# A change to a kernel

A Trainium2 kernel in raw Bass. Each change is traced through the code before it is run; then its result is given, and at the end why.

## The inputs

From the reference program:

~~~python
kernel_name = 'mk_xattn_seq_d2_seqx_r4_78b9ad'
~~~

The reference program's inputs, by name, type and shape:

~~~text
x: float32 [16, 128, 512]
ctx_2048: float32 [16, 128, 512]
L0_xattn_ln1_w: float32 [512]
L0_xattn_ln1_b: float32 [512]
L0_xattn_ln2_w: float32 [512]
L0_xattn_ln2_b: float32 [512]
L0_xattn_maa_x: float32 [512]
L0_xattn_maa_w1: float32 [512, 160]
L0_xattn_maa_w2: float32 [5, 32, 512]
L0_xattn_maa_stack: float32 [5, 512]
L0_xattn_time_decay: float32 [512]
L0_xattn_decay_w1: float32 [512, 64]
L0_xattn_decay_w2: float32 [64, 512]
L0_xattn_faaaa: float32 [32, 16]
L0_xattn_Wr: float32 [512, 512]
L0_xattn_Wk: float32 [512, 512]
L0_xattn_Wv: float32 [512, 512]
L0_xattn_Wg: float32 [512, 512]
L0_xattn_Wo: float32 [512, 512]
L0_xattn_gn_w: float32 [512]
L0_xattn_gn_b: float32 [512]
L0_xattn_ffn_maa_k: float32 [512]
L0_xattn_ffn_maa_r: float32 [512]
L0_xattn_ffn_Wk: float32 [512, 512]
L0_xattn_ffn_Wr: float32 [512, 512]
L0_xattn_ffn_Wv: float32 [512, 512]
L1_xattn_ln1_scale: float32 [512]
L1_xattn_ln1_offset: float32 [512]
L1_xattn_wq1: float32 [512, 2048]
L1_xattn_bq1: float32 [2048]
L1_xattn_wk1: float32 [512, 2048]
L1_xattn_bk1: float32 [2048]
L1_xattn_wv1: float32 [512, 2048]
L1_xattn_bv1: float32 [2048]
L1_xattn_wo1: float32 [2048, 512]
L1_xattn_bo1: float32 [512]
L1_xattn_bias_k1: float32 [1, 1, 16, 128]
L1_xattn_bias_v1: float32 [1, 1, 16, 128]
L1_xattn_ln2_scale: float32 [512]
L1_xattn_ln2_offset: float32 [512]
L1_xattn_wq2: float32 [512, 2048]
L1_xattn_bq2: float32 [2048]
L1_xattn_wk2: float32 [512, 2048]
L1_xattn_bk2: float32 [2048]
L1_xattn_wv2: float32 [512, 2048]
L1_xattn_bv2: float32 [2048]
L1_xattn_wo2: float32 [2048, 512]
L1_xattn_bo2: float32 [512]
L1_xattn_bias_k2: float32 [1, 1, 16, 128]
L1_xattn_bias_v2: float32 [1, 1, 16, 128]
L1_xattn_ln_mlp_scale: float32 [512]
L1_xattn_ln_mlp_offset: float32 [512]
L1_xattn_w_fc1: float32 [512, 2048]
L1_xattn_b_fc1: float32 [2048]
L1_xattn_w_fc2: float32 [2048, 512]
L1_xattn_b_fc2: float32 [512]
~~~

## The kernel

This version passes the check below. Parts that the changes do not touch are left out, as marked.

~~~python
from contextlib import ExitStack
import numpy as np
import concourse.bass as bass
from concourse import mybir
ALU = mybir.AluOpType
ACT = mybir.ActivationFunctionType
AX = mybir.AxisListType.X
F32 = mybir.dt.float32
FR = mybir.dt.float32r
P = 128
B, L, E = 16, 128, 512
EC = E // P
NQ = B // 4
QT = 4 * L
HS = 16
EPS = 1e-5
NH, KD = 16, 128
F = 2048
SCALE = float(KD) ** -0.5
LORA = 32
# ... lines 21 to 24 left out
NV = len(VEC_NAMES) * EC
class Steps:
    def __init__(self, engine, sem, base=0):
        self.engine, self.sem, self.base, self.n = engine, sem, base, 0
# ... lines 29 to 42 left out
        ins = v.bn_aggr(mv[:, b, :], stats[:, b, :])
# ... lines 44 to 51 left out
def time_mix(nc, io, x2):
    J = 6
    MIX = [None, 1, 3, 0, 2, 4]
    HALVES = 32
    with ExitStack() as ctx:
        def sb(n, s, d=F32):
            return ctx.enter_context(nc.sbuf_tensor("tm_" + n, s, d))
        def ps(n, s):
            return ctx.enter_context(nc.psum_tensor("tm_" + n, s, F32))
        def sem(n):
            return ctx.enter_context(nc.semaphore("tm_" + n))
        vec = sb("vec", [P, NV])
        ident = sb("ident", [P, P])
        head_sum = sb("head_sum", [P, P])
        head_mean = sb("head_mean", [P, P])
        head_mean4 = sb("head_mean4", [P, 32])
        unpack = sb("unpack", [P, EC, P])
        pick_k = sb("pick_k", [P, P + HS - 1])
        spread_v = sb("spread_v", [P, HS, P], FR)
        prev = sb("prev", [P, EC, B])
        eps = sb("eps", [P, 1])
        w_hi = sb("w_hi", [P, 5, EC, E], FR)
        w_lo = sb("w_lo", [P, 5, EC, E], FR)
        lora1 = (sb("lora1_hi", [P, EC, 160], FR), sb("lora1_lo", [P, EC, 160], FR))
        dec1 = (sb("dec1_hi", [P, EC, 64], FR), sb("dec1_lo", [P, EC, 64], FR))
        lora2 = sb("lora2", [P, E])
        lora2e = sb("lora2e", [LORA, E])
        dec2 = sb("dec2", [64, E])
        xq = sb("xq", [P, 4, E])
        stats = sb("stats", [P, 4, 6])
        mv = sb("mv", [P, 4, 2])
        std = sb("std", [P, 4])
        rstd = sb("rstd", [P, 4])
        s0 = sb("s0", [P, EC, HS, 4])
        xn = sb("xn", [P, EC, 4, L + 1])
        sx = sb("sx", [P, EC, QT])
        xf = sb("xf", [P, EC, QT])
        x_hi = sb("x_hi", [P, EC, QT], FR)
        x_lo = sb("x_lo", [P, EC, QT], FR)
        h5 = sb("h5", [P, QT])
        h5e = sb("h5e", [LORA, QT])
# ... lines 93 to 95 left out
        rr = sb("rr", [P, EC, QT])
# ... lines 97 to 102 left out
        first_in, const_in, small_in = sem("first_in"), sem("const_in"), sem("small_in")
        rr_in, gg_in, w_hi_ready, w_ready = sem("rr_in"), sem("gg_in"), sem("w_hi_ready"), sem("w_ready")
        x_in, s0_in, res_in, x2_out, quad_done = sem("x_in"), sem("s0_in"), sem("res_in"), sem("x2_out"), sem("quad_done")
# ... lines 106 to 122 left out
        prod = [sx[:, 0:2, :], sx[:, 2:4, :], xf[:, 0:2, :], xf[:, 2:4, :]]
        wo_bank = [mx[0], mx[1], pj[0], pj[1]]
        raw_spread = rr[:].rearrange("p a b -> p (a b)")
        raw_lora1 = sx[:, 0:2, :].rearrange("p a b -> p (a b)")[:, 0:640].rearrange("p (c m) -> p c m", c=EC)
        raw_dec1 = sx[:, 2, 0:256].rearrange("p (c m) -> p c m", c=EC)
        DVE_STEPS = 4 + 8 + 3
        FIRST = (("vec", vec), ("ident", ident), ("prev1", prev))
# ... lines 130 to 145 left out
        def _(sp):
            sp.dma_start(xq[:], io["x"][0:4].rearrange("b t e -> t b e")).then_inc(x_in, 16)
            for name, tile in FIRST:
                sp.dma_start(tile[:], io[name]).then_inc(first_in, 16)
            sp.dma_start(raw_lora1, io["lora1"]).then_inc(small_in, 16)
            sp.dma_start(raw_dec1, io["dec1"]).then_inc(small_in, 16)
            sp.dma_start(lora2[:], io["lora2"][0:P, :]).then_inc(const_in, 16)
            sp.dma_start(lora2e[:], io["lora2"][P:160, :]).then_inc(const_in, 16)
            for name, tile in CONSTS:
                sp.dma_start(tile[:], io[name]).then_inc(const_in, 16)
            sp.dma_start(rr[:], io["l0w"][0]).then_inc(rr_in, 16)
            sp.dma_start(gg[:], io["l0w"][1]).then_inc(gg_in, 16)
            sp.wait_ge(w_ready, 3)
            sp.dma_start(raw_spread, io["spread_v"]).then_inc(rr_in, 16)
            for j in range(2, 5):
                sp.wait_ge(w_ready, 2 + j)
                sp.dma_start(gg[:], io["l0w"][j]).then_inc(gg_in, 16)
            def quad(q, last):
                if not isinstance(q, int) or q > 0:
                    sp.wait_ge(scanned, q * (2 * HALVES))
                sp.dma_start(s0[:], io["s0"][bass.ds(q, 1)].rearrange("a p c d b -> (a p) c d b")).then_inc(s0_in, 16)
# ... lines 167 to 175 stand in the diff
            quad(NQ - 1, True)
            sp.wait_ge(x2_out, NQ * 16 + 16)
        @block.gpsimd
        def _(gp):
            gp.memset(eps[:], EPS).then_inc(ready, 1)
            gp.memset(wd[:], 0.0).then_inc(ready, 1)
            gp.memset(kk[:, :, :, 0:1], 1.0).then_inc(ready, 1)
            gp.memset(vv[:, :, :, 0:1], 0.0).then_inc(ready, 1)
            gp.memset(h5e[0:1, 0:1], 0.0).then_inc(x2_out, 16)
            with gp.Fori(0, NQ) as q:
                for t in range(HALVES):
                    if t >= 4:
                        gp.wait_ge(rs_used, q * HALVES + (t - 3))
                    gp.wait_ge(scanned, q * (2 * HALVES) + 2 * (t + 1))
                    g = t // 8
                    gp.tensor_tensor(prod[t % 4], state[t % 2], rr[:, g:g + 1, :].broadcast_to([P, 2, QT]), ALU.mult).then_inc(rs_ready, 1)
        @block.scalar
        def _(act):
            def split_w(j):
                if j == 0:
                    act.wait_ge(rr_in, 16)
                    raw = rr
                else:
                    act.wait_ge(gg_in, j * 16)
                    raw = gg
                act.activation(w_hi[:, j], raw[:], ACT.Copy).then_inc(w_hi_ready, 1)
            def roots(q):
                act.wait_ge(stats_ready, q + 1)
                act.activation(std[:, :], mv[:, :, 1], ACT.Sqrt, bias=eps[:]).then_inc(std_ready, 1)
            def quad(q, first):
                def hi(j, c):
                    act.wait_ge(xf_ready, q * (4 * J) + (4 * j + c + 1))
                    if j > 0:
                        x_used_wait(act, q, j - 1, c)
                    act.activation(x_hi[:, c, :], xf[:, c, :], ACT.Copy).then_inc(hi_ready, 1)
                def decay(f):
                    act.wait_ge(pj_full, q * 7 + (3 + f + 1))
                    if f > 0:
                        act.wait_ge(ew_ready, q * 4 + f)
                    col = VEC["time_decay"] + f
                    act.activation(ew[:], pj[(3 + f) % 2][:], ACT.Exp, bias=vec[:, col:col + 1]).then_inc(pj_free, 1)
# ... lines 217 to 222 stand in the diff
                            ins = act.activation(rr[:, f, :], vb[:, f, :], ACT.Copy)
                        elif j == 3:
                            ins = act.activation(kk[:, f, :, 1:L + 1], quad3(vb[:, f, :]), ACT.Copy)
                        elif j == 4:
                            ins = act.activation(vv[:, f, :, 1:L + 1], quad3(vb[:, f, :]), ACT.Copy)
                        else:
                            ins = act.activation(gg[:, f, :], vb[:, f, :], ACT.Silu)
                        ins.then_inc(f_free, 1)
                for c in range(EC):
                    act.wait_ge(xnT_full, q * 4 + (c + 1))
                    act.activation(xn[:, c, :, 1:L + 1], quad3(vb[:, c, :]), ACT.Identity,
                                   bias=vec[:, VEC["ln1_b"] + c:VEC["ln1_b"] + c + 1],
                                   scale=vec[:, VEC["ln1_w"] + c:VEC["ln1_w"] + c + 1]).then_inc(xn_ready, 1)
                for c in range(EC):
                    hi(0, c)
                for k, tile in ((0, h5), (1, h5e)):
# ... lines 239 to 290 left out
            quad(0, True)
            with act.Fori(1, NQ) as q:
                quad(q, False)
        @block.vector
        def _(v):
            def split_w(j):
                v.wait_ge(w_hi_ready, 3 if j == 0 else 4 + j)
                v.tensor_tensor(w_lo[:, j], (gg if j else rr)[:], w_hi[:, j], ALU.subtract).then_inc(w_ready, 1)
            def norm(q):
                def link(ins):
                    ins.then_inc(ln_step, 1)
                    v.wait_ge(ln_step, q + 1)
                v.wait_ge(x_in, q * 16 + 16)
                layernorm_dve(v, xq, xf, stats, mv, std, rstd, bn_done, stats_ready, std_ready, xn0_ready, q, link)
            def quad(q, first):
                steps = Steps(v, dve_step, q * DVE_STEPS)
# ... lines 307 to 313 stand in the diff
                    if c == 0:
                        v.wait_ge(xnT_full, q * 4 + 4)
                    m = VEC["maa_x"] + c
                    v.scalar_tensor_tensor(out=quad3(xf[:, c, :]), in0=quad3(sx[:, c, :]), scalar=vec[:, m:m + 1],
                                           in1=xn[:, c, :, 1:L + 1], op0=ALU.mult, op1=ALU.add).then_inc(xf_ready, 1)
                def lo(j, c):
                    v.wait_ge(hi_ready, q * (4 * J) + (4 * j + c + 1))
                    v.tensor_tensor(x_lo[:, c, :], xf[:, c, :], x_hi[:, c, :], ALU.subtract).then_inc(split_ready, 1)
                for c in range(EC):
                    lo(0, c)
                for j in range(1, J):
                    for c in range(EC):
                        s = VEC["stack%d" % MIX[j]] + c
                        n = (j - 1) * 4 + c
                        v.wait_ge(split_ready, q * (4 * J) + (4 * (j - 1) + c + 1))
                        v.wait_ge(mx_full, q * 20 + (n + 1))
                        v.scalar_tensor_tensor(out=xf[:, c, :], in0=mx[n % 2][:], scalar=vec[:, s:s + 1],
                                               in1=sx[:, c, :], op0=ALU.add, op1=ALU.mult).then_inc(mx_free, 1)
# ... lines 332 to 334 left out
                        v.tensor_tensor(quad3(xf[:, c, :]), quad3(xf[:, c, :]), xn[:, c, :, 1:L + 1], ALU.add).then_inc(xf_ready, 1)
# ... lines 336 to 339 left out
                for c in range(EC):
                    u = VEC["faaaa"] + c
                    v.scalar_tensor_tensor(out=quad3(sx[:, c, :]), in0=quad3(rr[:, c, :]), scalar=vec[:, u:u + 1],
# ... lines 343 to 351 left out
                def add_bonus(g):
                    v.wait_ge(acc_full, q * 4 + (g + 1))
                    v.tensor_tensor(vv[:, g, :, 1:L + 1], quad3(mx[g % 2][:]), vv[:, g, :, 1:L + 1], ALU.add).then_inc(att_ready, 1)
                for t in range(HALVES):
# ... lines 356 to 363 left out
                    for d in range(2):
                        v.tensor_tensor_scan(state[t % 2][:, d, :], wd[:, g].rearrange("p b t -> p (b t)"), pair[:, d, :], 0.0,
                                             ALU.mult, ALU.add).then_inc(scanned, 1)
# ... lines 367 to 372 left out
                    v.tensor_tensor(vv[:, c, :, 1:L + 1], vv[:, c, :, 1:L + 1], quad3(pj[c % 2][:]), ALU.subtract).then_inc(cent_ready, 1)
                v.wait_ge(gstd_ready, q + 1)
                v.reciprocal(ew[:], ew[:]).then_inc(grstd_ready, 1)
                for c in range(EC):
                    v.wait_ge(unpacked, q * 4 + (c + 1))
                    link(v.tensor_tensor(quad3(xf[:, c, :]), vv[:, c, :, 1:L + 1], quad3(vb[:, c, :]), ALU.mult))
                    w, b_ = VEC["gn_w"] + c, VEC["gn_b"] + c
                    link(v.tensor_scalar(xf[:, c, :], xf[:, c, :], vec[:, w:w + 1], vec[:, b_:b_ + 1], ALU.mult, ALU.add))
                    v.tensor_tensor(xf[:, c, :], xf[:, c, :], gg[:, c, :], ALU.mult).then_inc(y_ready, 1)
                    if c > 0:
                        v.wait_ge(y_hi_ready, q * 4 + c)
                        v.tensor_tensor(x_lo[:, c - 1, :], xf[:, c - 1, :], x_hi[:, c - 1, :], ALU.subtract).then_inc(y_split_ready, 1)
                v.wait_ge(y_hi_ready, q * 4 + EC)
                v.tensor_tensor(x_lo[:, EC - 1, :], xf[:, EC - 1, :], x_hi[:, EC - 1, :], ALU.subtract).then_inc(y_split_ready, 1)
                v.wait_ge(y_split_ready, q * 4 + EC)
                norm(q + 1)
# ... lines 389 to 395 stand in the diff
                assert steps.n == DVE_STEPS
            v.wait_ge(ready, 4)
            norm(0)
            v.wait_ge(w_hi_ready, 2)
            v.tensor_tensor(lora1[1][:], raw_lora1, lora1[0][:], ALU.subtract).then_inc(w_ready, 1)
            v.tensor_tensor(dec1[1][:], raw_dec1, dec1[0][:], ALU.subtract).then_inc(w_ready, 1)
            split_w(0)
            v.wait_ge(first_in, 16 * len(FIRST))
            v.wait_ge(w_ready, 3)
            quad(0, True)
            with v.Fori(1, NQ) as q:
                quad(q, False)
        @block.tensor
        def _(pe):
            def quad(q, first):
                def mix(j, c):
# ... lines 412 to 418 left out
                    else:
                        lhs, rhs = lora2e[:, c * P:(c + 1) * P], h5e[:]
# ... lines 421 to 450 left out
                for b in range(4):
                    pe.wait_ge(xn0_ready, q * 4 + (b + 1))
                    for c in range(EC):
                        ins = pe.transpose(vb[:, c, b * P:(b + 1) * P], xf[:, b, c * P:(c + 1) * P], ident[:])
                        if b == 3:
                            ins.then_inc(xnT_full, 1)
                if first:
                    pe.wait_ge(const_in, N_CONST)
# ... lines 459 to 480 left out
                for c in range(EC):
# ... lines 482 to 486 left out
                    pe.matmul(pj[c % 2][:], head_sum[:], sx[:, c, :], start=True, stop=True).then_inc(bonus_full, 1)
# ... lines 488 to 534 left out
                for c in range(EC):
                    pe.wait_ge(y_split_ready, q * 4 + (c + 1))
                    for b in range(4):
                        ins = mm3(pe, wo_bank[b][:], (x_hi[:, c, b * P:(b + 1) * P], x_lo[:, c, b * P:(b + 1) * P]),
# ... lines 539 to 545 left out
def channel_mix(nc, io, x2, x3):
    with ExitStack() as ctx:
        def sb(n, s, d=F32):
            return ctx.enter_context(nc.sbuf_tensor("cm_" + n, s, d))
        def ps(n, s):
            return ctx.enter_context(nc.psum_tensor("cm_" + n, s, F32))
        def sem(n):
            return ctx.enter_context(nc.semaphore("cm_" + n))
        vec = sb("vec", [P, NV])
        ident = sb("ident", [P, P])
        prev = sb("prev", [P, EC, B])
        eps = sb("eps", [P, 1])
        rest = sb("rest", [1, 1])
# ... lines 559 to 568 left out
        sx = sb("sx", [P, EC, QT])
# ... lines 570 to 579 left out
        const_in, w_in, w_hi_ready, w_ready = sem("const_in"), [sem("w_in%d" % j) for j in range(3)], sem("w_hi_ready"), sem("w_ready")
        x_in, res_in, x3_out, added, ready = sem("x_in"), sem("res_in"), sem("x3_out"), sem("added"), sem("ready")
# ... lines 582 to 590 left out
        def _(sp):
            sp.dma_start(xq[:], x2[0:4].rearrange("b t e -> t b e")).then_inc(x_in, 16)
            for tile, name in ((vec, "vec"), (ident, "ident"), (prev, "prev0")):
                sp.dma_start(tile[:], io[name]).then_inc(const_in, 16)
            for j in range(3):
                sp.dma_start(raw[j][:], io["l0w"][5 + j]).then_inc(w_in[j], 16)
            def load_and_store(q, more):
                if more:
                    sp.wait_ge(xn0_ready, q * 4 + 4)
                    sp.dma_start(xq[:], x2[bass.ds(q * 4 + 4, 4)].rearrange("b t e -> t b e")).then_inc(x_in, 16)
                sp.wait_ge(x3_out, q * 16 + 16)
                sp.dma_start(xres[:], x2[bass.ds(q * 4, 4)].rearrange("b t e -> t b e")).then_inc(res_in, 16)
                sp.wait_ge(added, q * 4 + 4)
                sp.dma_start(x3[bass.ds(q * 4, 4)].rearrange("b t e -> t b e"), xres[:]).then_inc(x3_out, 16)
# ... lines 605 to 609 left out
        def _(gp):
            gp.memset(eps[:], EPS).then_inc(ready, 1)
            gp.memset(rest[:], 0.0).then_inc(x3_out, 16)
        @block.scalar
        def _(act):
# ... lines 615 to 620 left out
            def normalised(q):
                act.wait_ge(xnT_full, q + 1)
                for c in range(EC):
                    act.activation(xn[:, c, :, 1:L + 1], tr[:, c, :].rearrange("p (b t) -> p b t", b=4), ACT.Identity,
                                   bias=vec[:, VEC["ln2_b"] + c:VEC["ln2_b"] + c + 1],
                                   scale=vec[:, VEC["ln2_w"] + c:VEC["ln2_w"] + c + 1]).then_inc(xn_ready, 1)
# ... lines 627 to 644 left out
            act.wait_ge(const_in, 48)
# ... lines 646 to 661 left out
        def _(v):
# ... lines 663 to 673 left out
            def shift(q):
                v.tensor_copy(xn[:, :, :, 0], prev[:, :, bass.ds(q * 4, 4)]).then_inc(prev_ready, 1)
                v.wait_ge(prev_ready, q + 1)
                for c in range(EC):
                    v.wait_ge(xn_ready, q * 4 + (c + 1))
                    v.tensor_tensor(sx[:, c, :].rearrange("p (b t) -> p b t", b=4), xn[:, c, :, 0:L],
                                    xn[:, c, :, 1:L + 1], ALU.subtract).then_inc(sx_ready, 1)
            def mix(q, j, name):
                for c in range(EC):
                    v.wait_ge(sx_ready, q * 4 + (c + 1))
                    m = VEC[name] + c
                    v.scalar_tensor_tensor(out=xf[j][:, c, :].rearrange("p (b t) -> p b t", b=4),
                                           in0=sx[:, c, :].rearrange("p (b t) -> p b t", b=4), scalar=vec[:, m:m + 1],
                                           in1=xn[:, c, :, 1:L + 1], op0=ALU.mult, op1=ALU.add).then_inc(xf_ready, 1)
# ... lines 688 to 697 left out
            def add(q):
                v.wait_ge(res_in, q * 16 + 16)
                for b in range(4):
# ... lines 701 to 704 left out
                    v.tensor_tensor(xres[:, b, :], xres[:, b, :], gy[:, b, :], ALU.add).then_inc(added, 1)
# ... lines 706 to 708 left out
            v.wait_ge(const_in, 48)
# ... lines 710 to 714 left out
            with v.Fori(0, NQ - 1) as q:
# ... lines 716 to 723 left out
                add(q)
            square(NQ - 1)
            add(NQ - 1)
        @block.tensor
        def _(pe):
            def transpose(q):
                for b in range(4):
                    pe.wait_ge(xn0_ready, q * 4 + (b + 1))
                    for c in range(EC):
                        ins = pe.transpose(tr[:, c, b * P:(b + 1) * P], lnx[:, b, c * P:(c + 1) * P], ident[:])
# ... lines 734 to 759 left out
            pe.wait_ge(const_in, 48)
# ... lines 761 to 773 left out
def cross_attend(nc, io, x3, out):
# ... lines 775 to 785 left out
    with ExitStack() as ctx:
        def sb(n, s, d=F32):
            return ctx.enter_context(nc.sbuf_tensor("ca_" + n, s, d))
        def two(n, s):
            return (sb(n + "_hi", s, FR), sb(n + "_lo", s, FR))
        def sem(n):
            return ctx.enter_context(nc.semaphore("ca_" + n))
        vec = sb("vec", [P, NV])
        hv = sb("hv", [P, 11 * NH])
        ident = sb("ident", [P, P])
        eps = sb("eps", [P, 1])
        bo = sb("bo", [P, 3, E])
# ... lines 798 to 801 left out
        lt = sb("lt", [P, 4, E])
        lh = sb("lh", [P, EC, QT])
# ... lines 804 to 807 left out
        sq, sk, sv = sb("sq", [P, EC, 256]), sb("sk", [P, EC, 256]), sb("sv", [P, EC, 256])
        so = sb("so", [P, 2, E])
        gelu = sk[:].rearrange("p (k a) m -> p k (a m)", k=2)
        wq, wk, wv = two("wq", [P, EC, 256]), two("wk", [P, EC, 256]), two("wv", [P, EC, 256])
# ... lines 812 to 817 left out
        cT = [two("ct%d" % i, [P, QT]) for i in range(2)]
        mxs = [sb("mx%d" % i, [P, 4]) for i in range(2)]
        nbs = [sb("nb%d" % i, [P, 4]) for i in range(2)]
        sms = [sb("sm%d" % i, [P, 4]) for i in range(2)]
        rss = [sb("rs%d" % i, [P, 4]) for i in range(2)]
        pb = sb("pb", [P, HT, NH])
        dbias = sb("dbias", [P, NH, NH])
        db = two("db", [P, 2, NH])
        bvs = sb("bvs", [NH, E])
        pbT = sb("pbT", [NH, HT * L])
        ps = ctx.enter_context(nc.psum_tensor("ca_ps", [P, 8, QT], F32))
        const_in, ready, bk_hi, bk_split = sem("const_in"), sem("ready"), sem("bk_hi"), sem("bk_split")
        x_in, c_in, out_done = [[sem("%s%d" % (n, quad)) for quad in range(2)] for n in ("x_in", "c_in", "out_done")]
        c_hi, c_split = sem("c_hi"), sem("c_split")
        wq_in, wk_in, wv_in, wo_in = sem("wq_in"), sem("wk_in"), sem("wv_in"), sem("wo_in")
        wq_hi, wk_hi, wv_hi, wo_hi = sem("wq_hi"), sem("wk_hi"), sem("wv_hi"), sem("wo_hi")
# ... lines 834 to 840 stand in the diff
        rs_done, norm_done = sem("rs_done"), sem("norm_done")
        tr_full, pt_hi, pt_split = sem("tr_full"), sem("pt_hi"), sem("pt_split")
        pv_full, ct_hi, ct_split = sem("pv_full"), sem("ct_hi"), sem("ct_split")
        act_waited = sem("act_waited")
        db_hi, db_ready, bvs_ready = sem("db_hi"), sem("db_ready"), sem("bvs_ready")
        fc1_full, gelu_ready, u_hi, u_split = sem("fc1_full"), sem("gelu_ready"), sem("u_hi"), sem("u_split")
        class Slot:
            def __init__(self, h, st, g, quad, proj=True, attn=True):
                self.h, self.st, self.g, self.quad, self.proj, self.attn = h, st, g, quad, proj, attn
                s = g * 2 + quad
                self.s = s
                self.n = h * 32 + (st * 16 + s)
                self.gu = g if quad else g - 1
                self.qu = 1 - quad
                self.ring = h * HALF + (st * STAGE + s * 10 - (4 if attn else 0))
                self.projected = self.ring - (0 if isinstance(g, int) and s <= 1 else 4)
# ... lines 857 to 875 left out
                self.u = pT if quad == 0 else cT
                self.u_last = cT if quad == 0 else pT
        def mlp_slots(engine, h, slot, second_norm, next_ctx):
            slot(MlpSlot(h, 0, 0, outp=False))
            second_norm()
            slot(MlpSlot(h, 0, 1))
            next_ctx(0)
            with engine.Fori(1, G) as g:
                slot(MlpSlot(h, g, 0))
                slot(MlpSlot(h, g, 1))
            next_ctx(1)
            slot(MlpSlot(h, G, 0, proj=False))
        def wait_apart(act):
            act.sem_inc(act_waited, 1)
        def head_col(st, kind, g, hd):
            return hv[:, bass.ds(g * 2 + ((st * 5 + HV[kind]) * NH + hd), 1)]
# ... lines 892 to 904 stand in the diff
                    sp.dma_start(xres[:, quad * 4:quad * 4 + 4, :],
                                 x3[bass.ds(h * HT + quad * 4, 4)].rearrange("b t e -> t b e")).then_inc(x_in[quad], 16)
                for st in range(2):
                    with sp.Fori(0, G) as g:
                        gq, gk = h * 24 + (st * 8 + g), h * 16 + (st * 8 + g)
                        sp.wait_ge(wv_split, gk + 1)
                        sp.dma_start(sv[:], io["wv"][bass.ds(g + (st * 8 + 1), 1)].rearrange("a p c m -> (a p) c m")).then_inc(wv_in, 16)
                        sp.wait_ge(wo_split, gq + 1)
                        sp.dma_start(so[:], io["wo"][bass.ds(g + st * 8, 1)].rearrange("a p c m -> (a p) c m")).then_inc(wo_in, 16)
                        sp.wait_ge(wq_split, (gq + 1) * 2)
                        sp.dma_start(sq[:], io["wq"][bass.ds(g + (st * 8 + 1), 1)].rearrange("a p c m -> (a p) c m")).then_inc(wq_in, 16)
                        sp.wait_ge(wk_split, gk + 1)
                        sp.dma_start(sk[:], io["wk"][bass.ds(g + (st * 8 + 1), 1)].rearrange("a p c m -> (a p) c m")).then_inc(wk_in, 16)
                def mlp_weights(g):
                    gq = h * 24 + (16 + g)
                    sp.wait_ge(wo_split, gq + 1)
                    sp.dma_start(so[:], io["wo"][bass.ds(g + 16, 1)].rearrange("a p c m -> (a p) c m")).then_inc(wo_in, 16)
                    sp.wait_ge(wq_split, (gq + 1) * 2)
                    sp.dma_start(sq[:], io["wq"][bass.ds(g + 17, 1)].rearrange("a p c m -> (a p) c m")).then_inc(wq_in, 16)
                def other_ctx(quad):
                    sp.dma_start(lh[:], io["ctxT"][:, :, bass.ds(h * (-HT * L) + (HT * L + quad * QT), QT)]).then_inc(c_in[quad], 16)
# ... lines 926 to 931 left out
                with sp.Fori(2, G) as g:
                    mlp_weights(g)
                for quad in range(2):
                    sp.wait_ge(evacuated, h * HALF + (HALF + RING - 4 * (1 - quad)))
                    sp.dma_start(out[bass.ds(h * HT + quad * 4, 4)].rearrange("b t e -> t b e"),
                                 xres[:, quad * 4:quad * 4 + 4, :]).then_inc(out_done[quad], 16)
            for quad in range(2):
                sp.wait_ge(out_done[quad], 3 * 16)
        @block.gpsimd
        def _(gp):
            gp.memset(eps[:], EPS).then_inc(ready, 1)
            gp.memset(dbias[:], 0.0).then_inc(ready, 1)
            for hd in range(2):
                gp.memset(kT[hd][0][:, :, L + 1:KW].bitcast(F32), 0.0).then_inc(ready, 1)
                gp.memset(kT[hd][1][:, :, L + 1:KW].bitcast(F32), 0.0).then_inc(ready, 1)
            for s, n in ((out_done[0], 16), (out_done[1], 16), (wo_split, 1), (evacuated, RING), (exp_done, 1),
# ... lines 948 to 954 stand in the diff
                        gp.wait_ge(xn0_ready, (h * 3 + st) * 8 + (quad * 4 + 4))
                        for b in range(quad * 4, quad * 4 + 4):
                            ins = gp.tensor_tensor(xres[:, b, :], xres[:, b, :], bo[:, st, :], ALU.add)
                        ins.then_inc(bo_added, 1)
        @block.scalar
        def _(act):
            def split_q(gq, k):
                act.wait_ge(wq_in, (gq + 1) * 16)
                act.activation(wq[0][:, :, k * P:(k + 1) * P], sq[:, :, k * P:(k + 1) * P], ACT.Copy).then_inc(wq_hi, 1)
            def split_one(w, raw, w_in, w_hi, g):
                act.wait_ge(w_in, (g + 1) * 16)
                act.activation(w[0][:], raw[:], ACT.Copy).then_inc(w_hi, 1)
            def project_hi(S, i):
                k = S.order[i]
                act.wait_ge(ring_full, S.ring + (i + 1))
                src = ps[:, i % RING, :]
# ... lines 971 to 998 left out
            def h_his(st, j, quad):
# ... lines 1000 to 1002 left out
                for c in (2, 3):
                    w, b_ = VEC["s%d" % (st + 1)] + c, VEC["o%d" % (st + 1)] + c
                    act.activation(lh[:, c, :], ps[:, LN_BANKS[c], :], ACT.Identity, bias=vec[:, b_:b_ + 1],
                                   scale=vec[:, w:w + 1]).then_inc(lh_act, 1)
                for c in range(EC):
                    if c < 2:
                        act.wait_ge(lh_ready, j * 4 + (quad * 2 + c + 1))
                    else:
                        act.wait_ge(lh_act, j * 4 + (quad * 2 + c - 1))
                    act.activation(h2[0][:, c, quad * QT:(quad + 1) * QT], lh[:, c, :], ACT.Copy).then_inc(h_hi, 1)
            def ctx_hi(quad, tile, n):
                act.wait_ge(c_in[quad], n * 16 + 16)
                act.activation(c2[0][:, :, quad * QT:(quad + 1) * QT], tile[:], ACT.Copy).then_inc(c_hi, 1)
            def first_slot(S):
# ... lines 1017 to 1020 left out
                split_one(wv, sv, wv_in, wv_hi, S.gk)
# ... lines 1022 to 1043 left out
            def slot(S):
# ... lines 1045 to 1047 left out
                if S.quad == 0:
                    split_one(wv, sv, wv_in, wv_hi, S.gk)
                else:
                    split_one(wo, so, wo_in, wo_hi, S.gq)
# ... lines 1052 to 1064 left out
                if S.quad == 1:
                    split_one(wk, sk, wk_in, wk_hi, S.gk + 1)
                project_hi(S, 5)
            def mlp_slot(S):
                if S.outp:
                    act.wait_ge(ring_full, S.out0)
                if S.proj and S.quad == 1:
                    split_one(wo, so, wo_in, wo_hi, S.gq)
                if S.proj:
                    for k in range(2):
                        act.wait_ge(fc1_full, S.n * 2 + (k + 1))
                        act.wait_ge(u_split, S.n * 2 + (k + 1))
                        wait_apart(act)
                        act.activation(gelu[:, k, :], ps[:, BANK_SC + k, :], ACT.Gelu,
                                       bias=hv[:, bass.ds(S.g * 2 + (10 * NH + k), 1)]).then_inc(gelu_ready, 1)
                        if S.quad == 1:
# ... lines 1081 to 1095 stand in the diff
                h_his(2, h * 3 + 2, 0)
                roots(h * 3 + 2, 1)
                mlp_slots(act, h, mlp_slot, lambda: h_his(2, h * 3 + 2, 1), lambda quad: ctx_hi(quad, lh, h + 1))
        @block.vector
        def _(v):
            def split_q(gq, k):
                v.wait_ge(wq_hi, gq * 2 + (k + 1))
                v.tensor_tensor(wq[1][:, :, k * P:(k + 1) * P], sq[:, :, k * P:(k + 1) * P], wq[0][:, :, k * P:(k + 1) * P],
                                ALU.subtract).then_inc(wq_split, 1)
            def split_one(w, raw, w_hi, w_split, g):
                v.wait_ge(w_hi, g + 1)
                v.tensor_tensor(w[1][:], raw[:], w[0][:], ALU.subtract).then_inc(w_split, 1)
            def add_output(idx, b, bank):
                v.wait_ge(ring_full, idx + 1)
                v.tensor_tensor(xres[:, b, :], xres[:, b, :], ps[:, bank, :], ALU.add).then_inc(evacuated, 1)
            def project_lo(S, i):
# ... lines 1112 to 1119 left out
                if k % 2 == 0:
                    v.scalar_tensor_tensor(out=qT[hd][1][:], in0=src, scalar=head_col(S.st, "bq", S.g, hd),
                                           in1=qT[hd][0][:], op0=ALU.add, op1=ALU.subtract).then_inc(evacuated, 1)
                else:
                    for t in range(2):
                        v.tensor_scalar(kT[hd][t][:, :, L:L + 1],
                                        bias_k[t][:, bass.ds(S.g * 2 + (S.st * NH + hd), 1)].rearrange("p (a b) -> p a b", b=1).broadcast_to([P, 4, 1]),
                                        1.0, None, ALU.mult)
                    v.scalar_tensor_tensor(out=kT[hd][1][:, :, 0:L], in0=src.rearrange("p (b t) -> p b t", b=4),
                                           scalar=head_col(S.st, "bk", S.g, hd), in1=kT[hd][0][:, :, 0:L],
                                           op0=ALU.add, op1=ALU.subtract).then_inc(evacuated, 1)
# ... lines 1131 to 1136 left out
            def normalise(S, hd):
# ... lines 1138 to 1143 left out
                v.tensor_scalar(pb[:, S.qu * 4:S.qu * 4 + 4, bass.ds(S.gu * 2 + hd, 1)], pr[hd][:, :, L:L + 1], 1.0, None,
# ... lines 1145 to 1148 left out
            def context_lo(S, hd):
                v.wait_ge(ct_hi, S.n * 2 + (hd - 1))
                v.scalar_tensor_tensor(out=cT[hd][1][:], in0=ps[:, BANK_PV, :], scalar=head_col(S.st, "bv", S.gu, hd),
                                       in1=cT[hd][0][:], op0=ALU.add, op1=ALU.subtract).then_inc(ct_split, 1)
# ... lines 1153 to 1158 left out
            def ln_apply(quad, b):
                v.tensor_scalar(lt[:, b, :], xres[:, quad * 4 + b, :], mv[:, b, 0:1], rstd[:, b:b + 1], ALU.subtract,
                                ALU.mult).then_inc(xn0_ready, 1)
            def h_los(st, j, quad):
# ... lines 1163 to 1165 left out
                for c in (0, 1):
                    w, b_ = VEC["s%d" % (st + 1)] + c, VEC["o%d" % (st + 1)] + c
                    v.tensor_scalar(lh[:, c, :], ps[:, LN_BANKS[c], :], vec[:, w:w + 1], vec[:, b_:b_ + 1], ALU.mult, ALU.add).then_inc(lh_ready, 1)
                for c in range(EC):
                    v.wait_ge(h_hi, j * 8 + (quad * 4 + c + 1))
                    v.tensor_tensor(h2[1][:, c, quad * QT:(quad + 1) * QT], lh[:, c, :], h2[0][:, c, quad * QT:(quad + 1) * QT],
# ... lines 1172 to 1177 left out
            def ctx_lo(quad, tile, n):
                v.wait_ge(c_hi, n * 2 + (quad + 1))
                v.tensor_tensor(c2[1][:, :, quad * QT:(quad + 1) * QT], tile[:], c2[0][:, :, quad * QT:(quad + 1) * QT],
                                ALU.subtract).then_inc(c_split, 1)
            def first_slot(S):
# ... lines 1183 to 1185 left out
                v.tensor_tensor(dbias[:].rearrange("p a b -> p (a b)")[:, 0:NH * NH:NH + 1], hv[:, col[0]:col[0] + NH],
                                hv[:, col[1]:col[1] + NH], ALU.subtract).then_inc(dbias_ready, 1)
# ... lines 1188 to 1191 left out
                split_one(wv, sv, wv_hi, wv_split, S.gk)
# ... lines 1193 to 1238 left out
            def slot(S):
# ... lines 1240 to 1243 left out
                if S.quad == 0:
                    split_one(wv, sv, wv_hi, wv_split, S.gk)
                else:
                    split_one(wo, so, wo_hi, wo_split, S.gq)
                    v.tensor_scalar(db[0][:], dbias[:, bass.ds(S.g * 2, 2), :], 1.0, None, ALU.mult).then_inc(db_hi, 1)
                    v.wait_ge(db_hi, S.gk + 1)
                    v.tensor_tensor(db[1][:], dbias[:, bass.ds(S.g * 2, 2), :], db[0][:], ALU.subtract).then_inc(db_ready, 1)
# ... lines 1251 to 1263 left out
                if S.quad == 1:
                    split_one(wk, sk, wk_hi, wk_split, S.gk + 1)
                project_lo(S, 5)
                v.wait_ge(bo_added, (S.h * 3 + S.st) * 2 + (S.qu + 1))
                for b in range(4):
                    add_output(S.out0 + b, S.qu * 4 + b, b % RING)
            def mlp_slot(S):
                if S.proj and S.quad == 1:
                    split_one(wo, so, wo_hi, wo_split, S.gq)
                if S.proj:
                    for k in range(2):
                        if S.quad == 1:
                            split_q(S.gq + 1, k)
                        v.wait_ge(u_hi, S.n * 2 + (k + 1))
                        v.tensor_tensor(S.u[k][1][:], gelu[:, k, :], S.u[k][0][:], ALU.subtract).then_inc(u_split, 1)
                if S.outp:
# ... lines 1280 to 1285 stand in the diff
                            bias_k[0][:].rearrange("p (s h) -> p s h", s=2), ALU.subtract).then_inc(bk_split, 1)
# ... lines 1287 to 1297 stand in the diff
                    attention_slots(v, h, st, first_slot, slot, last_slot)
                j = h * 3 + 2
                h_los(2, j, 0)
                ln_stats(j, 1)
                ln_second(j)
                mlp_slots(v, h, mlp_slot, lambda: h_los(2, j, 1), lambda quad: ctx_lo(quad, lh, h + 1))
        @block.tensor
        def _(pe):
            def ring_wait(idx):
                pe.wait_ge(evacuated, idx + 1)
            def project(S, i, h_count=None):
                k, bank = S.order[i], i % RING
                ring_wait(S.ring + i)
                if k < 4:
                    hd = k // 2
                    w, x = (wq, h2) if k % 2 == 0 else (wk, c2)
                    if k % 2 == 0:
                        pe.wait_ge(wq_split, S.gq * 2 + (hd + 1))
                    else:
                        pe.wait_ge(wk_split, S.gk + 1)
# ... lines 1318 to 1322 left out
                else:
                    pe.wait_ge(wv_split, S.gk + 1)
                    for b in range(2):
                        t0 = S.quad * QT + ((k - 4) * 2 + b) * L
                        for c in range(EC):
                            ins = mm3(pe, ps[:, bank, b * 256:(b + 1) * 256], [t[:, c, t0:t0 + L] for t in c2],
                                      [t[:, c, :] for t in wv], c == 0, c == EC - 1)
# ... lines 1330 to 1339 left out
            def transpose(S, hd):
                pe.wait_ge(norm_done, S.n * 2 + (hd - 1))
                for b in range(4):
                    ins = pe.transpose(ps[:, BANK_TR + hd, b * L:(b + 1) * L], pr[hd][:, b, 0:L], ident[:])
# ... lines 1344 to 1366 left out
            def ln_transpose(j, quad):
                for b in range(4):
                    pe.wait_ge(xn0_ready, j * 8 + (quad * 4 + b + 1))
                    for c in range(EC):
                        ins = pe.transpose(ps[:, LN_BANKS[c], b * P:(b + 1) * P], lt[:, b, c * P:(c + 1) * P], ident[:])
# ... lines 1372 to 1387 left out
            def last_slot(S):
                def bias_weights(quad):
                    idx = S.ring + quad * 9
                    ring_wait(idx)
                    for b in range(4):
                        ins = pe.transpose(ps[0:NH, quad, b * P:(b + 1) * P], pb[:, quad * 4 + b, :], ident[:])
# ... lines 1394 to 1430 left out
            def mlp_slot(S):
                if S.proj:
                    for k in range(2):
                        pe.wait_ge(wq_split, S.gq * 2 + (k + 1))
                        if S.outp:
                            pe.wait_ge(gelu_ready, S.n * 2 + (k - 1))
                        for c in range(EC):
                            if isinstance(S.g, int) and S.g == 0 and k == 0:
                                pe.wait_ge(h_split, (S.h * 3 + 2) * 8 + (S.quad * 4 + c + 1))
                            ins = mm3(pe, ps[:, BANK_SC + k, :], [t[:, c, k * P:(k + 1) * P] for t in wq],
                                      [t[:, c, S.quad * QT:(S.quad + 1) * QT] for t in h2], c == 0, c == EC - 1)
                        ins.then_inc(fc1_full, 1)
                if S.outp:
                    pe.wait_ge(u_split, S.n * 2 + 2)
                    pe.wait_ge(wo_split, (S.gq + 2) if S.quad == 1 else (S.gq + 1))
                    for b in range(4):
                        ring_wait(S.out0 + b)
                        for k in range(2):
# ... lines 1449 to 1455 stand in the diff
                    attention_slots(pe, h, st, first_slot, slot, last_slot)
                j = h * 3 + 2
                ln_transpose(j, 0)
                mlp_slots(pe, h, mlp_slot, lambda: ln_transpose(j, 1), lambda quad: None)
def build(nc, io, out):
    x2 = nc.dram_tensor("x2_dram", (B, L, E), F32, kind="Internal").ap()
    time_mix(nc, io, x2)
    x3 = nc.dram_tensor("x3_dram", (B, L, E), F32, kind="Internal").ap()
    channel_mix(nc, io, x2, x3)
    cross_attend(nc, io, x3, out)
def vec_table(a):
    return np.ascontiguousarray(a.reshape(-1, EC, P).transpose(2, 0, 1).reshape(P, -1))
def w_tiles(w, m):
    k, n = w.shape
    return np.ascontiguousarray(w.reshape(k // P, P, n // m, m).transpose(2, 1, 0, 3))
def layouts(i):
# ... lines 1472 to 1478 left out
    a["vec"] = vec_table(np.stack(vecs))
    a["ident"] = np.eye(P, dtype=np.float32)
# ... lines 1481 to 1505 left out
    a["ctxT"] = ctx.reshape(B * L, EC, P).transpose(2, 1, 0)
    a["head_vec"] = np.stack([i[p + n + s].reshape(NH, KD) for s in "12" for n in ("bq", "bk", "bv", "bias_k", "bias_v")]
                             + [i[p + "b_fc1"].reshape(NH, P)]).transpose(2, 0, 1).reshape(P, -1)
    a["bo"] = np.broadcast_to(np.stack([i[p + "bo1"], i[p + "bo2"], i[p + "b_fc2"]]), (P, 3, E))
# ... lines 1510 to 1512 left out
    a["wk"] = np.concatenate(k + [k[0][0:1]])
    v = [w_tiles(i[p + n], 256) for n in ("wv1", "wv2")]
    a["wv"] = np.concatenate(v + [v[0][0:1]])
    a["wo"] = np.concatenate([i[p + n].reshape(NH // 2, 2, P, E).transpose(0, 2, 1, 3) for n in ("wo1", "wo2", "w_fc2")])
    return {k: np.ascontiguousarray(v) for k, v in a.items()}
def kernel(**inputs):
# ... lines 1519 to 1522 left out
    io = {n: nc.dram_tensor(f"in_{n}", a.shape, mybir.dt.from_np(a.dtype), kind="ExternalInput").ap() for n, a in arrays.items()}
    out = nc.dram_tensor("out_dram", (B, L, E), F32, kind="ExternalOutput").ap()
    build(nc, io, out)
    r = _run(nc, [{f"in_{n}": a for n, a in arrays.items()}], core_ids=[0])
    return r.results[0]["out_dram"]
~~~

## The check

Each version is built for the chip and then run in the instruction-level simulator with its race detector on. The run must end, and the outputs must be finite and agree with the reference within bounds. A version can fail by a data race, a semaphore race, a deadlock, NaN or inf, wrong values, a read of memory that it has not written, or a refusal by the build. The simulator fills memory that was never written with NaN and refuses most reads of bytes that still belong to an earlier tile.

## Change 1, to the kernel above

~~~diff
--- before.py
+++ after.py
@@ -167,9 +167,9 @@
                 sp.wait_ge(xn0_ready, q * 4 + 4)
                 sp.dma_start(xq[:], io["x"][bass.ds(0 if last else q * 4 + 4, 4)].rearrange("b t e -> t b e")).then_inc(x_in, 16)
                 sp.wait_ge(acc_full, q * 4 + 4)
-                sp.dma_start(sx[:], io["x"][bass.ds(q * 4, 4)].rearrange("b t e -> t b e")).then_inc(res_in, 16)
+                sp.dma_start(rr[:], io["x"][bass.ds(q * 4, 4)].rearrange("b t e -> t b e")).then_inc(res_in, 16)
                 sp.wait_ge(quad_done, q + 1)
-                sp.dma_start(x2[bass.ds(q * 4, 4)].rearrange("b t e -> t b e"), sx[:]).then_inc(x2_out, 16)
+                sp.dma_start(x2[bass.ds(q * 4, 4)].rearrange("b t e -> t b e"), rr[:]).then_inc(x2_out, 16)
             quad(0, False)
             with sp.Fori(1, NQ - 1) as q:
                 quad(q, False)
@@ -217,6 +217,8 @@
                     act.wait_ge(pj_free, q * 7 + (3 + f + 1))
                     act.activation(wd[:, f, :, 1:L], quad3(ew[:])[:, :, 0:L - 1], ACT.Exp, scale=-1.0).then_inc(ew_ready, 1)
                 def evacuate(j):
+                    if j == 2:
+                        act.wait_ge(x2_out, q * 16 + 16)
                     for f in range(EC):
                         act.wait_ge(f_full, q * 16 + ((j - 2) * 4 + f + 1))
                         if j == 2:
@@ -307,7 +309,6 @@
                 link = steps.link
                 v.tensor_copy(xn[:, :, :, 0], prev[:, :, bass.ds(q * 4, 4)]).then_inc(prev_ready, 1)
                 v.wait_ge(prev_ready, q + 1)
-                v.wait_ge(x2_out, q * 16 + 16)
                 for c in range(EC):
                     v.wait_ge(xn_ready, q * 4 + (c + 1))
                     link(v.tensor_tensor(quad3(sx[:, c, :]), xn[:, c, :, 0:L], xn[:, c, :, 1:L + 1], ALU.subtract))
@@ -389,7 +390,7 @@
                 v.wait_ge(res_in, q * 16 + 16)
                 for b in range(4):
                     v.wait_ge(wo_full, q * 4 + (b + 1))
-                    ins = v.tensor_tensor(sx[:, b, :], sx[:, b, :], wo_bank[b][:], ALU.add)
+                    ins = v.tensor_tensor(rr[:, b, :], rr[:, b, :], wo_bank[b][:], ALU.add)
                     if b < 3:
                         link(ins)
                 ins.then_inc(quad_done, 1)
@@ -834,7 +835,7 @@
         wq_split, wk_split, wv_split, wo_split = sem("wq_split"), sem("wk_split"), sem("wv_split"), sem("wo_split")
         bn_done, stats_ready, std_ready, xn0_ready = sem("bn_done"), sem("stats_ready"), sem("std_ready"), sem("xn0_ready")
         ln_step, lnT_full, lh_ready, h_hi, h_split = sem("ln_step"), sem("lnT_full"), sem("lh_ready"), sem("h_hi"), sem("h_split")
-        lh_act = sem("lh_act")
+        lh_act, bo_in = sem("lh_act"), sem("bo_in")
         bo_added, dbias_ready = sem("bo_added"), sem("dbias_ready")
         ring_full, evacuated, p_hi = sem("ring_full"), sem("evacuated"), sem("p_hi")
         sc_full, mx_done, max_done, exp_done = sem("sc_full"), sem("mx_done"), sem("max_done"), sem("exp_done")
@@ -892,13 +893,14 @@
         block = ctx.enter_context(nc.Block())
         @block.sync
         def _(sp):
-            for tile, name in ((vec, "vec"), (ident, "ident"), (hv, "head_vec"), (bo, "bo")):
+            sp.dma_start(lh[:], io["ctxT"][:, :, 0:QT]).then_inc(c_in[0], 16)
+            sp.dma_start(sk[:], io["wk"][0]).then_inc(wk_in, 16)
+            for tile, name in ((vec, "vec"), (ident, "ident"), (hv, "head_vec")):
                 sp.dma_start(tile[:], io[name]).then_inc(const_in, 16)
+            sp.dma_start(sv[:], io["wv"][0]).then_inc(wv_in, 16)
+            sp.dma_start(lt[:], io["ctxT"][:, :, QT:2 * QT]).then_inc(c_in[1], 16)
             sp.dma_start(sq[:], io["wq"][0]).then_inc(wq_in, 16)
-            sp.dma_start(sk[:], io["wk"][0]).then_inc(wk_in, 16)
-            sp.dma_start(sv[:], io["wv"][0]).then_inc(wv_in, 16)
-            for quad, tile in ((0, lh), (1, lt)):
-                sp.dma_start(tile[:], io["ctxT"][:, :, quad * QT:(quad + 1) * QT]).then_inc(c_in[quad], 16)
+            sp.dma_start(bo[:], io["bo"]).then_inc(bo_in, 16)
             with sp.Fori(0, 2) as h:
                 for quad in range(2):
                     sp.wait_ge(out_done[quad], h * 16 + 16)
@@ -948,7 +950,7 @@
                          (ct_split, 1), (tr_full, 2)):
                 gp.memset(pb[0:1, 0, 0:1], 0.0).then_inc(s, n)
                 gp.drain()
-            gp.wait_ge(const_in, 64)
+            gp.wait_ge(bo_in, 16)
             with gp.Fori(0, 2) as h:
                 for st in range(3):
                     for quad in range(2):
@@ -1081,15 +1083,15 @@
                             split_q(S.gq + 1, k)
                         act.wait_ge(gelu_ready, S.n * 2 + (k + 1))
                         act.activation(S.u[k][0][:], gelu[:, k, :], ACT.Copy).then_inc(u_hi, 1)
-            act.wait_ge(const_in, 64)
+            split_one(wk, sk, wk_in, wk_hi, 0)
+            ctx_hi(0, lh, 0)
+            act.wait_ge(const_in, 48)
             act.activation(bias_k[0][:].rearrange("p (s h) -> p s h", s=2),
                            hv[:, 0:10 * NH].rearrange("p (s k h) -> p s k h", s=2, k=5)[:, :, HV["bias_k"], :], ACT.Copy).then_inc(bk_hi, 1)
             act.wait_ge(ready, 6)
+            ctx_hi(1, lt, 0)
             split_q(0, 0)
             split_q(0, 1)
-            split_one(wk, sk, wk_in, wk_hi, 0)
-            ctx_hi(0, lh, 0)
-            ctx_hi(1, lt, 0)
             with act.Fori(0, 2) as h:
                 for st in range(2):
                     attention_slots(act, h, st, first_slot, slot, last_slot)
@@ -1280,6 +1282,8 @@
                     v.wait_ge(bo_added, (S.h * 3 + 2) * 2 + (2 - S.quad))
                     for b in range(4):
                         add_output(S.out0 + b, (1 - S.quad) * 4 + b, b % RING)
+            split_one(wk, sk, wk_hi, wk_split, 0)
+            ctx_lo(0, lh, 0)
             v.wait_ge(bk_hi, 1)
             v.tensor_tensor(bias_k[1][:].rearrange("p (s h) -> p s h", s=2),
                             hv[:, 0:10 * NH].rearrange("p (s k h) -> p s k h", s=2, k=5)[:, :, HV["bias_k"], :],
@@ -1287,11 +1291,9 @@
             v.memset(std[:], 1.0).then_inc(u_split, 2)
             v.wait_ge(bk_split, 1)
             v.wait_ge(ready, 6)
+            ctx_lo(1, lt, 0)
             split_q(0, 0)
             split_q(0, 1)
-            split_one(wk, sk, wk_hi, wk_split, 0)
-            ctx_lo(0, lh, 0)
-            ctx_lo(1, lt, 0)
             v.wait_ge(c_split, 2)
             with v.Fori(0, 2) as h:
                 for st in range(2):
@@ -1449,7 +1451,7 @@
                             ins = mm3(pe, ps[:, b % RING, :], [t[:, b * L:(b + 1) * L] for t in S.u_last[k]],
                                       [t[:, k, :] for t in wo], k == 0, k == 1)
                         ins.then_inc(ring_full, 1)
-            pe.wait_ge(const_in, 64)
+            pe.wait_ge(const_in, 48)
             pe.wait_ge(ready, 6)
             with pe.Fori(0, 2) as h:
                 for st in range(2):
~~~

### Trace

1. The diff, hunk by hunk.
 - time_mix SP: the residual load (`res_in`) and the x2 store (`x2_out`) use `rr` instead of `sx`.
 - time_mix ScalarE: `evacuate(2)` gains `act.wait_ge(x2_out, q * 16 + 16)`.
 - time_mix VectorE: `v.wait_ge(x2_out, q * 16 + 16)` is removed before the `sx` subtraction.
 - time_mix VectorE: the residual addition works on `rr`.
 - cross_attend: new semaphore `bo_in`.
 - cross_attend SP: loads reordered; three loads remain on `const_in` (48), and `bo` counts on `bo_in`.
 - GpSimd waits `bo_in` 16.
 - ScalarE and VectorE: the first `wk` split and context quad 0 come before the constants, context quad 1 before `split_q`.
 - PE waits `const_in` 48.

2. Shapes of the new residual buffer. `rr` is `[P, EC, QT]` = [128, 4, 512] fp32, like `sx`. The DRAM view "t b e" is [128, 4, 512]. `rr[:, b, :]` is 512 wide, as is `wo_bank[b]`. One operand of the addition is in PSUM and one in SBUF, which VectorE may take.

3. Does the load overwrite `rr` while it is being read? In the printed lines `rr` is read by the bonus `scalar_tensor_tensor` on VectorE and by GpSimd's `prod[t % 4] = state * rr[g]`. SP waits `acc_full >= q*4+4`. For q=0 that is 4, the end of the fourth group, whose sums consume products up to t=31. The PE lines that wait `rs_ready` are left out, but a PE sum of a product must follow that product. The bonus read is earlier still: `bonus_full` matmuls read its result from `sx`. The load lands after the readers.

4. Does the next quad overwrite `rr` before the store leaves? The writer is `act.activation(rr[:, f, :], vb[:, f, :], ACT.Copy)` in `evacuate(2)`. `x2_out` receives 16 from the GpSimd memset and 16 per store. At q=0 the wait is 16, met by the memset. At q=1 it is 32, store 0 finished. At q=3 it is 64, store 2 finished. SP's final wait is NQ*16+16 = 80 = 16 + 4*16. Each count needs every earlier increment, since store q is issued only after `quad_done` q+1, which depends on the evacuation that waited. No mixed fill. The `rr` reuse is covered.

5. Can that wait close a cycle? Store q-1 needs `quad_done` q, which VectorE gives at the end of quad q-1, before it starts quad q. ScalarE at `evacuate(2)` of quad q owes nothing to quad q-1, so no cycle forms.

6. Is `sx` still protected after the wait is removed? SP no longer touches `sx`. The last readers of `sx` in a quad are the bonus matmuls and the PE sums of `prod[0]`, `prod[1]`. VectorE waits `acc_full` q*4+(g+1) in `add_bonus` within quad q and starts the shift of q+1 later, after `wo_full`. `sx` stays ordered.

7. What else did the removed wait order? The 16 that meets `x2_out` at q=0 comes from `gp.memset(h5e[0:1, 0:1], 0.0).then_inc(x2_out, 16)`. This is a real write, to element [0,0] of `h5e`. `h5e` is then written by ScalarE in `for k, tile in ((0, h5), (1, h5e))` and read by PE as `h5e[:]` in `mix`. Before the change the chain was: memset, `x2_out` 16, VectorE wait, `sx`, `xf_ready`, ScalarE `hi(0, c)`, PE, ScalarE write of `h5e`. That ordered the memset before the write.

8. Which order remains? The first four GpSimd memsets increment `ready`; VectorE does `v.wait_ge(ready, 4)`. The `h5e` memset is the fifth, issued after them, and counts only on `x2_out`. `ready` at 4 says the first four are complete and nothing of the fifth. GpSimd's next signal is `rs_ready` inside its loop, long after the mixes.

9. Does the new ScalarE wait stand early enough? It is in `evacuate(2)`, before `f_full` of the receptance projection. That projection needs mix j=2, which is built from the LoRA mixes whose operand is `h5`. The `h5e` write follows `for c in range(EC): hi(0, c)`, in the printed order and by dependency ahead of any evacuation. So for q=0 ScalarE writes the whole `h5e` with no wait on `x2_out`. VectorE reached `xf_ready` through `x_in`, `ready` 4, `first_in`, `w_ready`; none carries the fifth memset. ScalarE's lines 239 to 290 are left out in part; another wait on `x2_out` there is not visible. In the printed lines the memset and the activation write one address from two engines unordered. If the memset landed late, PE would also read a zero in `h5e[0, 0]`. The Trainium skill's architecture page says engines run in parallel and synchronise only through semaphores, and unsynchronised access to the same memory is a hazard.

10. cross_attend SP order and counts. `const_in` now gets 3*16 = 48, awaited as 48 by ScalarE and PE. `bo` gets 16 on `bo_in`; its printed reader is GpSimd's addition, after `bo_in` 16. The SP prefetch of `sk` waits `wk_split` 1, `sv` waits `wv_split` 1, `sq` waits `wq_split` 2.

11. Early splits. ScalarE `split_one(wk, ..., 0)` waits `wk_in` 16, and VectorE waits `wk_hi` 1. `ctx_hi(0, lh, 0)` waits `c_in[0]` 16; `c_hi` becomes 1; `ctx_lo` waits 1, then 2 for quad 1 from `lt`. Both engines use the same order: wk, context 0, bias, context 1, q. VectorE needs `hv` only after `bk_hi` 1, which ScalarE gives after `const_in` 48. No circular wait and no unwritten operand. These reads need nothing from GpSimd's `ready` memsets.

12. Weighing. The `rr` reuse and the cross_attend reorder close on their waits. The remaining fault is the lost edge from GpSimd's `h5e` memset to ScalarE's first `h5e` write, present on every schedule as a missing order and met in the first quad. Values would probably come out right in time, so the forecast is that the race detector reports it; the left-out ScalarE lines are the main uncertainty.

Verdict before the run: it fails with a data race (chance of passing: 23 in 100).

### Result

The version failed with a data race.

~~~text
RaceCondition: Single-core race (core 0)
WRITE(tm_h5e) without proper synchronization with prior op WRITE(tm_h5e) which is Pool instruction #9, but this WRITE is only synchronized with Pool instructions through #8.
Prior Instruction I-133 :  PL Memset out=[dt.float32@tm_h5e_set:[[512, 1], [1, 1]]] mode=Const constant=0  update:S[tm_x2_out]+=16
Current Instruction I-387 : ACT Activation wait:S[tm_pj_full]>=2 out=[dt.float32@tm_h5e_set:[[512, 32], [1, 512]]] in=[dt.float32@tm_pj1_set:[[512, 32], [1, 512]], 0, 1, 0] func=ActivationFunctionType.Tanh  update:S[tm_pj_free]++1
~~~

## Trying a fix

Steps 7 to 9 found this: I-133, Pool instruction #9, is the `h5e` memset; I-387, ScalarE's Tanh into all 32 rows, is synchronized only through Pool #8. The repair orders ScalarE after `x2_out` 16 before quad 0.

~~~diff
--- before.py
+++ after.py
@@ -291,4 +291,5 @@
             split_w(0)
             act.wait_ge(first_in, 16 * len(FIRST))
+            act.wait_ge(x2_out, 16)
             quad(0, True)
             with act.Fori(1, NQ) as q:
~~~

The memset alone supplies 16 and waits for nothing, so no cycle forms; ScalarE's first `h5e` write follows it. Store 0 adds to `x2_out` only after `quad_done` 1, which depends on ScalarE's work after the new wait, so no stray count arises. Left-out readers of `rr` after `acc_full`, or a second fault among the reordered loads of cross_attend, remain possible, but the printed waits close both parts. Chance of passing: 85 in 100.

The patched version passed the check.

The run confirms that the added wait closes the reported race and that no other fault shows; the patched version was not run on a chip. The patch cures the fault and keeps every line of change 1. It holds all of ScalarE's quad 0 behind the memset, though only the `h5e` write needs that. For quad 0 the wait in `evacuate(2)` is now redundant. The cross_attend hunks were not tested alone.

## Why change 1 failed

The rule, from the message and the Trainium skill's architecture page: only a semaphore orders two engines, and a count covers just the instructions that supply it and what is ordered before them. Before the change VectorE's `x2_out` wait, ahead of the `sx` subtraction, protected the pair. On a chip the missing order is real, but a late memset is unlikely: it directly follows four other memsets, while the Tanh follows a long chain. Not run.

The trace in hindsight. The forecast was right. Steps 7 to 9 decided it and hold. Step 3's list of the printed readers of `rr` is incomplete: both engines' `split_w(0)` also read it, in the setup, and SP's `sp.wait_ge(w_ready, 3)` stands after those reads, so they do not meet the residual load. Step 6's "SP no longer touches `sx`" is false for the setup, where SP still loads `raw_lora1` and `raw_dec1`, both views of `sx`. VectorE reads them in its two subtractions and then does `v.wait_ge(w_ready, 3)` before quad 0, so these reads do not meet its first `sx` write. Step 9 left open a further wait in the left-out ScalarE lines; the message settles that none orders the pair. Step 3 rested on left-out PE lines for the products' readers. The pass of the patched version, which keeps the `rr` reuse and the cross_attend reorder, settles those doubts for the simulator only.

To carry over. When a wait is removed or moved, list every increment that could meet it, the priming ones included, and check whether the instruction carrying each increment, or one ordered before it, shares bytes with anything that the wait alone kept after it, where at least one of the two writes them.
